# A change to a kernel

A Trainium2 kernel in raw Bass for eight cores. Each change is traced through the code before it is run; then its result is given, and at the end why.

## The inputs

The reference program's inputs, by name, type and shape, before any split over the cores:

~~~text
L0_attn_x: float32 [8, 256, 256]
L0_attn_wq: float32 [256, 2048]
L0_attn_wk: float32 [256, 2048]
L0_attn_wv: float32 [256, 2048]
L0_attn_conv_q: float32 [4, 2048]
L0_attn_conv_k: float32 [4, 2048]
L0_attn_conv_v: float32 [4, 2048]
L0_attn_wfa: float32 [256, 128]
L0_attn_wfb: float32 [128, 16]
L0_attn_wb: float32 [256, 16]
L0_attn_wga: float32 [256, 128]
L0_attn_wgb: float32 [128, 2048]
L0_attn_a_log: float32 [16]
L0_attn_dt_bias: float32 [16]
L0_attn_o_norm_w: float32 [128]
L0_attn_wo: float32 [2048, 256]
L0_attn_ln1_w: float32 [256]
L0_attn_ln2_w: float32 [256]
L0_attn_w_gate: float32 [256, 1024]
L0_attn_w_up: float32 [256, 1024]
L0_attn_w_down: float32 [1024, 256]
L0_ffn_router_w: float32 [256, 8]
L0_ffn_Wa: float32 [8, 256, 128]
L0_ffn_Wb: float32 [8, 128, 256]
~~~

## The kernel

This version passes the check below. Parts that the changes do not touch are left out, as marked.

~~~python
from contextlib import ExitStack
import concourse.bass as bass
from concourse import mybir
F32 = mybir.dt.float32
F32R = mybir.dt.float32r
U32 = mybir.dt.uint32
ALU = mybir.AluOpType
ACT = mybir.ActivationFunctionType
AX = mybir.AxisListType
LOG_EXP = "natural_log_exp_and_others"
SILU = "silu_and_others"
CORES = 8
P = 128
T, D = 256, 256
KT = D // P
TT_ = T // P
H, DH = 16, 128
TAPS = 4
# ... lines 19 to 23 left out
PER = 2
UNITS = H // PER
CH = PER * TT_
# ... lines 27 to 29 left out
SUB = 32
SUBS = P // SUB
BATCH = 2
BATCHES = UNITS // BATCH
POOL_SUMS = 6
INVERT_STEPS = 10
SHARE = (0, 0, 9, 11)
ROUND_STEPS = ((2, 7, 0, 0), (0, 3, 2, 2), (0, 1, 3, 0))
FAR_BATCH = 2
PIECES = 8
PIECE = KT * INNER // PIECES
BLOCKS = BATCH * CH * SUBS
# ... lines 42 to 47 stand in the diff
def wait(eng, sem, value):
    if value > 0:
        eng.wait_ge(sem, value)
def spread(ap, shape, axis=2):
    return ap.unsqueeze(axis).to_broadcast(shape)
# ... lines 53 to 65 left out
class Steps:
    def __init__(self, sem):
        self.sem, self.count = sem, 0
    def next(self):
        self.count += 1
        return self.sem, 1
    def wait(self, eng):
        eng.wait_ge(self.sem, self.count)
def three_products(nc, out, left, right, halves, first=True, last=True, right_low=None, **more):
    passes = [(a, b, k) for a, b in ((0, 0), (1, 0), (0, 1)) for k in range(halves)]
    for i, (a, b, k) in enumerate(passes):
# ... lines 77 to 81 left out
def by_chunk(x):
    return x.rearrange("p (c i) -> p c i", c=CH)
def half(ap, second):
    return ap.rearrange("p (b c) i -> p b c i", c=TT_)[:, :, second, :]
def by_tile(bank):
    return bank[:].rearrange("p (t d) -> p t d", t=TT_)
def allocate(nc, ctx):
    def sb(name, shape, dt=F32):
        place[name] = -(-nc.sbuf_base // 32) * 32
        return ctx.enter_context(nc.sbuf_tensor(name, shape, dt))
# ... lines 92 to 111 left out
    g.both = sb("both", [P, TT_])
# ... lines 113 to 126 left out
    g.z = sb("z", [P, TT_, H])
    g.zb = sb("zb", [P, TT_, H])
    g.az = sb("az", [P, TT_, H])
    g.ez = sb("ez", [P, TT_, H])
    g.lz = sb("lz", [P, TT_, H])
    g.ezb = sb("ezb", [P, TT_, H])
    g.softplus = sb("softplus", [P, TT_, H])
    g.decay = sb("decay", [P, H, TT_])
    g.ezb1 = sb("ezb1", [P, TT_, H])
# ... lines 136 to 138 left out
    g.rk = sb("u_rk", [P, UNITS * CH])
    g.cs = sb("u_cs", [P, UNITS * CH])
# ... lines 141 to 147 stand in the diff
    g.ident = sb("ident", [P, P])
    g.ident_r = sb("ident_r", [P, P], F32R)
    g.upto = sb("upto", [P, P])
    g.after = sb("after", [P, P])
# ... lines 152 to 156 left out
    g.onorm = sb("onorm", [P, 1])
# ... lines 158 to 160 left out
    g.gT = room[:].rearrange("p (u n) -> p u n", u=UNITS)
    g.router = sb("router", [P, KT, NE])
    room = sb("projections_or_mlp", [P, WSLOTS * 3 * KT * PER * DH])
# ... lines 164 to 167 left out
    g.wgb = sb("wgb", [LOW, WSLOTS, PER * DH])
    g.wo = sb("wo", [P, OSLOTS, PER, D])
    g.wfa = sb("wfa", [P, KT, LOW])
    g.wga = sb("wga", [P, KT, LOW])
    g.wfb = sb("wfb", [LOW, H])
    g.wbeta = sb("wbeta", [P, KT, H])
    g.a_log = sb("a_log", [P, H])
    g.ea = sb("ea", [P, H])
    g.dtb = sb("dtb", [P, H])
    g.conv_rows = sb("conv_rows", [TAPS * H, 3, P])
    g.taps = sb("conv_taps", [P, 3 * TAPS, H])
# ... lines 179 to 187 left out
    g.gateT = sb("gateT", [LOW, T])
    g.topi = sb("topi", [P, TT_, NE], U32)
# ... lines 190 to 195 stand in the diff
    g.conv = [sb(f"conv{c}", [P, N]) for c in range(3)]
    g.qT = sb("qT", [P, UNITS, N])
    g.kT = sb("kT", [P, UNITS, N])
    g.vT = sb("vT", [P, UNITS, N])
    g.Pt = sb("Pt", [P, UNITS, CH, P])
    g.Lt = sb("Lt", [P, UNITS, CH, P])
    g.Kd = sb("Kd", [P, UNITS, PER, DH])
# ... lines 203 to 209 left out
    g.F1 = sb("F1", [P, CH, SUB])
    g.F2 = sb("F2", [P, CH, 2 * SUB])
# ... lines 212 to 219 stand in the diff
    g.wo_lo = rounded("wo_lo", "wo", 0, [P, OSLOTS, PER, D])
    g.second = g.hc[0]
    g.act_g = g.conv[0:2]
    g.act_m = g.hc
    g.act_hi = [rounded(f"act_hi{i}", "vT", i * N, [P, N]) for i in range(2)]
    g.act_lo = [rounded(f"act_lo{i}", "vT", (2 + i) * N, [P, N]) for i in range(2)]
# ... lines 226 to 231 left out
    g.wa_parts = [rounded("wa_hi", "kT", 0, [P, KT, NE, RANK]), rounded("wa_lo", low, 0, [P, KT, NE, RANK])]
    g.wb_parts = [rounded("wb_hi", "kT", size, [P, NE, D]), rounded("wb_lo", low, size, [P, NE, D])]
    g.first_hidden = [x[:] for x in (g.hc[0], g.hc[1], g.conv[0], g.conv[1])]
    g.xn_parts = [rounded(f"xnT_{part}", "qT", i * N, [P, KT, T]) for i, part in enumerate(("hi", "lo"))]
    g.hidden = [[rounded(f"hidden{p}_hi", "qT", (2 + p) * N, [P, N]),
                 rounded(f"hidden{p}_lo", "vT", (UNITS // 2 + p) * N, [P, N])] for p in range(PAIRS)]
    g.bank = [ctx.enter_context(nc.psum_tensor(f"bank{i}", [P, N], F32)) for i in range(8)]
# ... lines 239 to 256 left out
        last = nc.vector.bn_stats(stats[:, t, :], x[:, t, :])
# ... lines 258 to 261 left out
        last = nc.vector.bn_aggr(mv[:, t, :], stats[:, t, :])
    last.then_inc(S(who + "_mv"), 1)
def expert_parts(g, p, second):
    if second:
# ... lines 266 to 271 left out
def norm_vector(nc, dve, g, S, n, x):
    stats_vector(nc, dve, g, S, n, x, "f", g.f_stats, g.f_mv)
    dve.wait_ge(S("rstd"), n + 1)
    for t in range(TT_):
        nc.vector.tensor_scalar(g.xn[:, t, :], x[:, t, :], g.f_mv[:, t, 0:1], g.rstd[:, t:t + 1], ALU.subtract,
                                ALU.mult).then_inc(S("xn"), 1)
    nc.vector.tensor_tensor(g.q1[:], g.f_mv[:, :, 1], g.rstd[:], ALU.mult).then_inc(*g.v.next())
    g.v.wait(dve)
    nc.vector.tensor_tensor(g.q2[:], g.q1[:], g.rstd[:], ALU.mult).then_inc(*g.v.next())
    g.v.wait(dve)
    nc.vector.tensor_scalar(g.q3[:], g.q2[:], float(D), 1e-24, ALU.mult, ALU.max).then_inc(S("q3"), 1)
def router_vector(nc, dve, g, S, n):
# ... lines 284 to 289 left out
        last = nc.vector.max(g.top[:, t, :], g.logits[:, t, :])
# ... lines 291 to 295 left out
        last = nc.vector.max_index(g.topi[:, t, :], g.top[:, t, :], g.logits[:, t, :])
# ... lines 297 to 310 left out
    nc.vector.tensor_tensor(g.hits[:], g.hit0[:], g.hit1[:], ALU.add).then_inc(*g.v.next())
    g.v.wait(dve)
    dve.wait_ge(S("ex"), n + 1)
    nc.vector.tensor_tensor(g.chosen[:], g.ex[:], g.hits[:], ALU.mult).then_inc(*g.v.next())
    g.v.wait(dve)
    nc.vector.tensor_reduce(g.total[:], g.chosen[:], AX.X, ALU.add).then_inc(*g.v.next())
# ... lines 317 to 323 left out
def weigh(nc, dve, g, S, n, e, x, out):
    dve.wait_ge(S("down"), n * NE + e + 1)
    for t in range(TT_):
        if e > 0:
            dve.wait_ge(S("weighed"), (n * NE + e - 1) * TT_ + t + 1)
        nc.vector.scalar_tensor_tensor(
            out=out[:, t, :], in0=down_bank(g, n, e)[:, t * D:(t + 1) * D], scalar=g.comb[:, t, e:e + 1],
            in1=(x if e == 0 else out)[:, t, :], op0=ALU.mult, op1=ALU.add).then_inc(S("weighed"), 1)
# ... lines 332 to 352 left out
        last = nc.vector.tensor_copy(g.taps[:, c * TAPS:(c + 1) * TAPS, :],
                                     g.bank[7][:, c * TAPS * H:(c + 1) * TAPS * H].rearrange("p (t h) -> p t h", t=TAPS))
    last.then_inc(S("taps_T"), 1)
def norm_scalar(nc, act, g, S, n):
# ... lines 357 to 359 left out
    nc.scalar.activation(g.rstd[:], g.lnv[:], ACT.Exp, scale=-0.5).then_inc(S("rstd"), 1)
def length_scalar(nc, act, g, S, n):
    act.wait_ge(S("q3"), n + 1)
    nc.scalar.activation(g.lnq[:], g.q3[:], ACT.Ln, scale=float(2 ** 40)).then_inc(*g.a.next())
    g.a.wait(act)
    nc.scalar.activation(g.rn[:], g.lnq[:], ACT.Exp, scale=-0.5, bias=13.862943611198906).then_inc(S("rn"), 1)
def router_scalar(nc, act, g, S, n):
    act.wait_ge(S("diff2"), n + 1)
    nc.scalar.activation(g.ex[:], g.diff2[:], ACT.Exp).then_inc(S("ex"), 1)
def first_scalar(nc, act, g, S):
    def hidden(p):
        act.wait_ge(S("up"), p + 1)
        nc.scalar.activation(g.first_hidden[p], g.bank[2 + p % 2][:], ACT.Copy).then_inc(S("hc"), 1)
    norm_scalar(nc, act, g, S, 0)
    act.wait_ge(S("xT"), 1)
    nc.scalar.activation(g.xnT[:, 0, :], g.bank[XT_BANKS[0]][:, 0:T], ACT.Copy).then_inc(S("xn_hi"), 1)
# ... lines 376 to 380 left out
def second_scalar(nc, act, g, S):
    norm_scalar(nc, act, g, S, 1)
    act.wait_ge(S("xT"), KT + 1)
    nc.scalar.activation(g.xn_parts[0].rearrange("p k t -> p (k t)"), g.bank[0][:], ACT.Copy).then_inc(S("xn_hi"), 1)
    length_scalar(nc, act, g, S, 1)
    def hidden(p):
# ... lines 387 to 389 left out
        nc.scalar.activation(g.hidden[p][0], g.bank[2 + p % 2][:], ACT.Copy).then_inc(S("hc"), 1)
# ... lines 391 to 480 left out
        for second in range(2):
# ... lines 482 to 490 left out
def gates_vector(nc, dve, g, S):
    for t in range(TT_):
        dve.wait_ge(S("weighed"), (NE - 1) * TT_ + t + 1)
        last = nc.vector.bn_stats(g.a_stats[:, t, :], g.x1[:, t, :])
# ... lines 495 to 498 left out
        last = nc.vector.bn_aggr(g.a_mv[:, t, :], g.a_stats[:, t, :])
    last.then_inc(S("a_mv"), 1)
    dve.wait_ge(S("both"), 1)
    for t in range(TT_):
        nc.vector.tensor_scalar(g.xn[:, t, :], g.x1[:, t, :], g.a_mv[:, t, 0:1], g.both[:, t:t + 1],
                                ALU.subtract, ALU.mult).then_inc(S("hid"), 1)
# ... lines 505 to 512 left out
    nc.vector.tensor_tensor(g.z[:], g.bank[4][:, 0:TT_ * H].rearrange("p (t h) -> p t h", t=TT_),
                            spread(g.dtb[:, :], [P, TT_, H], 1), ALU.add).then_inc(S("z"), 1)
    nc.vector.tensor_scalar(g.zb[:], g.bank[4][:, TT_ * H:2 * TT_ * H].rearrange("p (t h) -> p t h", t=TT_), -1.0, 80.0,
                            ALU.mult, ALU.min).then_inc(S("zb"), 1)
# ... lines 517 to 524 left out
def beta_vector(nc, dve, g, S):
    dve.wait_ge(S("ezb"), 1)
    nc.vector.tensor_scalar(g.ezb1[:], g.ezb[:], 1.0, None, ALU.add).then_inc(*g.v.next())
    g.v.wait(dve)
    nc.vector.reciprocal(g.beta[:].rearrange("p h t -> p t h"), g.ezb1[:]).then_inc(S("beta"), 1)
    dve.wait_ge(S("eg"), 1)
    nc.vector.tensor_scalar(g.neg_eg[:], g.eg[:], -1.0, None, ALU.mult)
def gates_scalar(nc, act, g, S):
    act.wait_ge(S("a_mv"), 1)
    nc.scalar.activation(g.lnr[:], g.a_mv[:, :, 1], ACT.Ln, scale=1.0 + EPS, bias=EPS * LN_EPS).then_inc(*g.a.next())
    g.a.wait(act)
    nc.scalar.activation(g.both[:], g.lnr[:], ACT.Exp, scale=-0.5).then_inc(S("both"), 1)
    nc.scalar.activation(g.lnv2[:], g.a_mv[:, :, 1], ACT.Ln, bias=LN_EPS).then_inc(*g.a.next())
    g.a.wait(act)
    nc.scalar.activation(g.rstd2[:], g.lnv2[:], ACT.Exp, scale=-0.5).then_inc(S("rstd2"), 1)
    act.wait_ge(S("small_in"), SMALL_LOADS * 16)
    nc.scalar.activation(g.ea[:], g.a_log[:], ACT.Exp).then_inc(S("ea"), 1)
    act.wait_ge(S("hidT"), 1)
    for k in range(KT):
        last = nc.scalar.activation(g.hT[:, k, :], g.bank[0][:, k * T:(k + 1) * T], ACT.Copy, scale=g.ln1[:, k:k + 1])
    last.then_inc(S("hT"), 1)
    act.wait_ge(S("low"), 1)
    nc.scalar.activation(g.fa[:], g.bank[6][:, 0:T], ACT.Copy).then_inc(S("fa"), 1)
def gate_functions(nc, act, g, S):
# ... lines 549 to 551 left out
    nc.scalar.activation(g.ez[:], g.az[:], ACT.Exp, scale=-1.0).then_inc(*g.a.next())
# ... lines 553 to 555 left out
    nc.scalar.activation(g.ezb[:], g.zb[:], ACT.Exp).then_inc(S("ezb"), 1)
def warm(nc, g, products, bank=7):
    for _ in range(products):
        nc.tensor.matmul(g.bank[bank][:, 0:P], g.ident[:], g.ident[:], start=True, stop=True)
def taps_tensor(nc, pe, g, S):
    pe.wait_ge(S("conv_in"), 48)
    for c in range(3):
        last = nc.tensor.transpose(g.bank[7][:, c * TAPS * H:(c + 1) * TAPS * H], g.conv_rows[:, c, :],
                                   g.ident[0:TAPS * H, 0:TAPS * H])
    last.then_inc(S("conv_T"), 1)
def gates_tensor(nc, pe, g, S):
    pe.wait_ge(S("taps_T"), 1)
    warm(nc, g, 18)
    for k in range(KT):
        for t in range(TT_):
            pe.wait_ge(S("hid"), t + 1)
            last = nc.tensor.transpose(g.bank[0][:, k * T + t * P:k * T + (t + 1) * P], g.xn[:, t, k * P:(k + 1) * P],
                                       g.ident[:])
# ... lines 574 to 577 left out
    for w, bank in ((g.wfa, 6), (g.wga, 5)):
# ... lines 579 to 581 left out
def gate_products(nc, pe, g, S):
    for t in range(TT_):
        for k in range(KT):
            nc.tensor.matmul(g.bank[4][:, (TT_ + t) * H:(TT_ + t + 1) * H], g.hT[:, k, t * P:(t + 1) * P],
                             g.wbeta[:, k, :], start=(k == 0), stop=(k == KT - 1))
    pe.wait_ge(S("fa"), 1)
    for t in range(TT_):
        last = nc.tensor.matmul(g.bank[4][:, t * H:(t + 1) * H], g.fa[:, t * P:(t + 1) * P], g.wfb[:], start=True,
                                stop=True)
    last.then_inc(S("gates"), 1)
# ... lines 592 to 597 stand in the diff
        pe.wait_ge(S("gateT"), 1)
        pe.wait_ge(S("taps_T"), 1)
    pe.wait_ge(S("gm"), u + 1)
    wait(pe, S("Pt"), u - 1)
    bank = g.bank[6 + u % 2]
# ... lines 603 to 608 left out
def turn_inverses(nc, pe, g, S, u):
    pe.wait_ge(S(f"y_in{u % YSLOTS}"), (u // YSLOTS + 1) * 16 * SUBS)
    wait(pe, S("Y"), u)
    for c in range(CH):
        last = nc.tensor.transpose(g.bank[1][:, c * P:(c + 1) * P], g.Y[u % YSLOTS][:, c, :], g.ident[:])
    last.then_inc(S("YT"), 1)
def merge_pairs(nc, pe, g, S, a):
    pe.wait_ge(S("TT"), a + 1)
    for c in range(CH):
        for q in (0, 2):
            last = nc.tensor.matmul(g.bank[1][sub(q + 1), c * SUB:(c + 1) * SUB], g.Lt[sub(q), a, c, sub(q + 1)],
                                    g.TT[sub(q), c, sub(q)], start=True, stop=True,
                                    tile_position=(q * SUB, (q + 1) * SUB))
    last.then_inc(S("F"), 1)
def turn_values(nc, pe, g, S, a):
    wait(pe, S("Vn"), a)
    for j in range(CH):
        last = nc.tensor.transpose(g.bank[0][:, j * P:(j + 1) * P], g.vT[:, a, j * P:(j + 1) * P], g.ident[:])
    last.then_inc(S("VT"), 1)
# ... lines 628 to 634 left out
        last = nc.tensor.matmul(bM[sub(1), (CH + c) * SUB:(CH + c + 1) * SUB], Y[sub(1), c, sub(1)],
                                g.F1[sub(1), c, :], start=True, stop=True, tile_position=(SUB, SUB))
# ... lines 637 to 640 left out
        last = nc.tensor.matmul(g.bank[1][LOW_HALF, c * 2 * SUB:(c + 1) * 2 * SUB], g.Lt[UP, a, c, LOW_HALF],
                                g.TT[UP, c, UP], start=True, stop=True, tile_position=(0, 2 * SUB))
# ... lines 643 to 646 left out
        last = nc.tensor.matmul(g.bank[1][UP, c * 2 * SUB:(c + 1) * 2 * SUB], g.F2[LOW_HALF, c, :],
                                g.Y[a % YSLOTS][LOW_HALF, c, LOW_HALF], start=True, stop=True,
                                tile_position=(2 * SUB, 0))
    last.then_inc(S("X'"), 1)
def copy_inverses(nc, act, g, S, u):
    act.wait_ge(S("YT"), u + 1)
    wait(act, S("F'"), u)
    nc.scalar.activation(g.TT[:], by_chunk(g.bank[1][:]), ACT.Copy).then_inc(S("TT"), 1)
# ... lines 655 to 657 left out
        last = nc.scalar.activation(g.F1[sub(q)], g.bank[1][sub(q), 0:CH * SUB].rearrange("p (c i) -> p c i", c=CH),
                                    ACT.Copy)
    last.then_inc(S("F1"), 1)
def copy_merged(nc, act, g, S, a):
# ... lines 662 to 665 left out
    nc.scalar.activation(g.TT[sub(1), :, sub(0)],
                         g.bank[1][sub(1), CH * SUB:2 * CH * SUB].rearrange("p (c i) -> p c i", c=CH),
                         ACT.Copy, scale=-1.0).then_inc(S("merged"), 1)
def copy_lower_half(nc, act, g, S, a):
    act.wait_ge(S("F'"), a + 1)
    nc.scalar.activation(g.F2[LOW_HALF], g.bank[1][LOW_HALF, 0:CH * 2 * SUB].rearrange("p (c i) -> p c i", c=CH),
                         ACT.Copy).then_inc(S("F2"), 1)
# ... lines 673 to 677 left out
def cols(u):
    return slice(u * CH, (u + 1) * CH)
# ... lines 680 to 682 left out
def front_vector(nc, dve, g, S):
# ... lines 684 to 697 left out
    def norm_sums(u):
        dve.wait_ge(S("k2"), u + 1)
        nc.vector.tensor_scalar(g.ssq[:, cols(u)], g.k2[:, cols(u)], EPS, None, ALU.add).then_inc(S("ssq"), 1)
    def norm_inverse(u):
        dve.wait_ge(S("ssq"), u + 1)
        nc.vector.reciprocal(g.rk[:, cols(u)], g.ssq[:, cols(u)]).then_inc(*g.v.next())
    def norm_beta(u):
        g.v.wait(dve)
        nc.vector.tensor_tensor(g.cs[:, cols(u)], g.rk[:, cols(u)],
                                g.beta[:].rearrange("p h t -> p (h t)")[:, cols(u)], ALU.mult).then_inc(*g.v.next())
    def lower(u):
        dve.wait_ge(S("KK"), u + 1)
        g.v.wait(dve)
        dve.wait_ge(S("Pt"), u + 1)
# ... lines 712 to 716 left out
    def scores(u):
        dve.wait_ge(S("KQ"), u + 1)
        dve.wait_ge(S("Kd"), u + 1)
        dve.wait_ge(S("Lt"), u + 1)
        nc.vector.tensor_tensor(g.Pt[:, u], by_chunk(g.bank[6][:]), g.Pt[:, u], ALU.mult).then_inc(S("QK"), 1)
# ... lines 722 to 726 left out
    for r in range(1, UNITS + 1):
# ... lines 728 to 744 left out
        if front:
            tap(r, 2, 0)
            tap(r, 2, 1)
            if r >= POOL_SUMS:
                dve.wait_ge(S("taps"), taps_done(r, 2))
                nc.vector.tensor_tensor(g.conv[2][:], g.conv[2][:], g.second[:], ALU.add).then_inc(S("v_sum"), 1)
def front_scalar(nc, act, g, S):
    def tap(u, c):
        act.wait_ge(S("qkv"), 3 * u + c + 1)
        wait(act, S("qkv_silu"), 3 * (u - 1) + c + 1)
        for s, room in ((0, g.conv[c]), (1, g.second))[:TAPS - VECTOR_TAPS[c]]:
# ... lines 756 to 758 left out
            for hh in range(PER):
                at = hh * T
                last = nc.scalar.activation(room[:, at + s:at + T], g.bank[c][:, at:at + T - s], ACT.Copy,
                                            scale=g.taps[:, c * TAPS + TAPS - 1 - s, u * PER + hh:u * PER + hh + 1])
        last.then_inc(S("tap"), 1)
    def silu(u, c):
# ... lines 765 to 768 left out
        nc.scalar.activation((g.qT, g.kT, g.vT)[c][:, u, :], g.conv[c][:], ACT.Silu).then_inc(S("qkv_silu"), 1)
    def squares(u, bank, ready, room, sums, done):
        act.wait_ge(S(ready), u + 1)
        for j in range(CH):
            last = nc.scalar.activation(room[:, j, :], bank[:, j * P:(j + 1) * P], ACT.Square,
                                        accum_out=sums[:, u * CH + j:u * CH + j + 1])
        last.then_inc(S(done), 1)
    def keys(u):
        act.wait_ge(S("Pt"), u + 1)
        for i in range(PER):
            j = i * TT_
            last = nc.scalar.activation(g.Kd[:, u, i, :], g.bank[3][:, j * P:(j + 1) * P], ACT.Copy,
                                        scale=g.Pt[:, u, j, P - 1:P])
        last.then_inc(S("Kd"), 1)
    def decays(u):
        act.wait_ge(S("D"), u + 1)
        nc.scalar.activation(g.Pt[:, u], by_chunk(g.bank[6 + u % 2][:]), ACT.Exp).then_inc(S("Pt"), 1)
    def square_room(u):
        return by_chunk(g.gT[:, u, :]) if u < UNITS - 1 else by_chunk(g.conv[2][:])
    def gate(u):
        act.wait_ge(S("gate"), u + 1)
        wait(act, S("q2s"), u + (u < UNITS - 1))
        nc.scalar.activation(g.gT[:, u, :], g.bank[7][:], ACT.Silu).then_inc(S("gT"), 1)
    act.wait_ge(S("taps_T"), 1)
    tap(0, 0)
    gate_functions(nc, act, g, S)
# ... lines 795 to 800 stand in the diff
    nc.scalar.preload_act_table_set(SILU)
    act.wait_ge(S("down"), NE)
# ... lines 803 to 831 left out
def front_tensor(nc, pe, g, S):
    def project(u, c):
        pe.wait_ge(S(f"unit_in{u % WSLOTS}"), (u // WSLOTS + 1) * 64)
        wait(pe, S("taps"), taps_done(u - 1, c))
        for hh in range(PER):
            for k in range(KT):
                last = nc.tensor.matmul(g.bank[c][:, hh * T:(hh + 1) * T],
                                        g.wqkv[:, u % WSLOTS, c, k, hh * DH:(hh + 1) * DH], g.hT[:, k, :],
                                        start=(k == 0), stop=(k == KT - 1))
        last.then_inc(S("qkv"), 1)
    def turn(u, bank, x, name):
        for j in range(CH):
            last = nc.tensor.transpose(bank[:, j * P:(j + 1) * P], x[:, u, j * P:(j + 1) * P], g.ident[:])
        last.then_inc(S(name), 1)
    def products(u, bank, x, name):
        for j in range(CH):
            at = slice(j * P, (j + 1) * P)
            last = nc.tensor.matmul(bank[:, at], g.kT[:, u, at], x[:, u, at], start=True, stop=True)
        last.then_inc(S(name), 1)
    def gate(u):
        wait(pe, S("gT"), u)
        for hh in range(PER):
            last = nc.tensor.matmul(g.bank[7][:, hh * T:(hh + 1) * T], g.wgb[:, u % WSLOTS, hh * DH:(hh + 1) * DH],
# ... lines 855 to 863 left out
    for r in range(1, UNITS + 1):
# ... lines 865 to 872 left out
        turn(u, g.bank[3], g.kT, "KT")
        wait(pe, S("Lt"), u)
        products(u, g.bank[5], g.kT, "KK")
# ... lines 876 to 878 left out
            turn_inverses(nc, pe, g, S, 0)
        if front and r > 1:
# ... lines 881 to 887 stand in the diff
        wait(pe, S("QK"), u)
        if u == 0:
            pe.wait_ge(S("Pt"), UNITS)
        products(u, g.bank[6], g.qT, "KQ")
        if not front:
            turn_values(nc, pe, g, S, 0)
# ... lines 894 to 910 left out
def invert(eng, ops, own, outer, g, S, z, j):
# ... lines 912 to 919 left out
    wait(eng, own.sem, own.count)
    ops.tensor_tensor(terms, spread(Lb[:, j, j + 1:], shape, 1), spread(Y[:, 0:width, j], shape), ALU.mult
# ... lines 922 to 924 left out
SPLIT_UNITS = UNITS - 2
def back_vector(nc, dve, g, S):
    turns = [(z, j) for z in range(BATCHES) for j in range(SHARE[z])]
    steps = Steps(S("vector_inv"))
    def some_steps(r, part):
        if r < len(ROUND_STEPS):
            for _ in range(min(ROUND_STEPS[r][part], len(turns))):
                invert(dve, nc.vector, steps, g.outer[1], g, S, *turns.pop(0))
    def add_projected(p, hh):
        dve.wait_ge(S("proj"), p + 1 + (hh if p == UNITS - 1 else 0))
        dve.wait_ge(S("fo"), p + 1)
        wait(dve, S("added"), p * PER + hh)
        for t in range(TT_):
            j = hh * TT_ + t
            last = nc.vector.scalar_tensor_tensor(
                out=g.res[:, t, :], in0=g.bank[6 + hh][:, t * D:(t + 1) * D],
                scalar=g.fo[:, p * CH + j:p * CH + j + 1], in1=g.res[:, t, :], op0=ALU.mult, op1=ALU.add)
            if t == TT_ - 1 or (p, hh) == (UNITS - 1, PER - 1):
# ... lines 943 to 948 stand in the diff
            nc.vector.tensor_tensor(half(g.U[b % 2], 0), half(by_chunk(g.bank[2][:]), 0),
                                    spread(g.cs[:, cols(b)].rearrange("p (b c) -> p b c", c=TT_)[:, :, 0],
                                           [P, PER, DH]), ALU.mult).then_inc(S("U0"), 1)
        if 0 <= p < UNITS:
# ... lines 953 to 965 stand in the diff
            dve.wait_ge(S("nk"), 1)
            wait(dve, S("W1"), a - 1)
            nc.vector.tensor_tensor(g.Vn[a % 2], by_chunk(g.bank[0][:]),
                                    spread(g.nk[:, cols(a)], [P, CH, DH]), ALU.mult).then_inc(S("Vn"), 1)
        some_steps(r, 1)
        if 0 <= b < UNITS:
            dve.wait_ge(S("KS"), b + 1)
            for j in (1, 3):
                last = nc.vector.scalar_tensor_tensor(
                    out=g.Vn[b % 2][:, j, :], in0=g.bank[3][:, j * DH:(j + 1) * DH],
                    scalar=g.neg_eg[:, b * CH + j:b * CH + j + 1], in1=g.Vn[b % 2][:, j, :], op0=ALU.mult, op1=ALU.add)
            last.then_inc(S("R1"), 1)
        if 0 <= o < SPLIT_UNITS:
# ... lines 979 to 981 left out
        if 0 <= b < UNITS:
            dve.wait_ge(S("W1"), b + 1)
            nc.vector.tensor_tensor(half(g.U[b % 2], 1), half(by_chunk(g.bank[2][:]), 1),
                                    spread(g.cs[:, cols(b)].rearrange("p (b c) -> p b c", c=TT_)[:, :, 1],
                                           [P, PER, DH]), ALU.mult).then_inc(S("U1"), 1)
# ... lines 987 to 993 stand in the diff
        if r == 0:
            dve.wait_ge(S("q2s"), UNITS)
            nc.vector.tensor_scalar(g.cq[:], g.q2sum[:], EPS, float(DH) * EPS, ALU.add, ALU.mult).then_inc(S("cq"), 1)
        some_steps(r, 2)
        if 0 <= b < SPLIT_UNITS:
# ... lines 999 to 1010 stand in the diff
    act.wait_ge(S("ssq"), UNITS)
    nc.scalar.activation(g.lnk[:], g.ssq[:], ACT.Ln).then_inc(*g.a.next())
    g.a.wait(act)
    nc.scalar.activation(g.nk[:], g.lnk[:], ACT.Exp, scale=0.5).then_inc(S("nk"), 1)
# ... lines 1015 to 1020 stand in the diff
            copy_merged(nc, act, g, S, a)
        if 0 <= b < UNITS:
            act.wait_ge(S("S"), b + 1)
            nc.scalar.activation(g.St[:], half(by_chunk(g.bank[2][:]), 1), ACT.Copy).then_inc(S("St"), 1)
        if a < UNITS:
            copy_lower_half(nc, act, g, S, a)
# ... lines 1027 to 1049 stand in the diff
            copy_inverses(nc, act, g, S, a + 1)
        if 0 <= o < UNITS:
            act.wait_ge(S("eo"), o + 1)
            nc.scalar.activation(g.lno[:, cols(o)], g.eo[:, cols(o)], ACT.Ln).then_inc(*g.a.next())
            g.a.wait(act)
            nc.scalar.activation(g.fo[:, cols(o)], g.lno[:, cols(o)], ACT.Exp, scale=-0.5).then_inc(S("fo"), 1)
def back_tensor(nc, pe, g, S):
    bW, bS, bO = g.bank[2], g.bank[3], g.bank[4]
    def project(o, hh):
        pe.wait_ge(S(f"wo_in{o % OSLOTS}"), (o // OSLOTS + 1) * 16)
        pe.wait_ge(S("OG"), o + 1)
        wait(pe, S("added"), (o - 1) * PER + hh + 1 if o else 0)
        if o == 0:
            pe.wait_ge(S("gT"), UNITS)
            pe.wait_ge(S("QK"), UNITS)
        if o < SPLIT_UNITS:
            pe.wait_ge(S("split_low"), 2 * o + 2)
        for t in range(TT_):
            j = hh * TT_ + t
            out = g.bank[6 + hh][:, t * D:(t + 1) * D]
            if o < SPLIT_UNITS:
                last = three_products(nc, out, lambda part, k: g.og_parts[part][:, o, j * P:(j + 1) * P],
                                      lambda part, k: (g.wo_hi[:, o], g.wo_lo[:, o % OSLOTS])[part][:, hh, :], 1)
            else:
                last = nc.tensor.matmul(out, g.OG[:, j * P:(j + 1) * P], g.wo[:, o % OSLOTS, hh, :], start=True,
# ... lines 1075 to 1080 stand in the diff
        merge, carry, read = a < UNITS, 0 <= b < UNITS, 0 <= o < UNITS
        if carry:
            Yb, Vn, U = g.Y[b % YSLOTS], g.Vn[b % 2], g.U[b % 2]
            pe.wait_ge(S("Y"), b + 1)
            pe.wait_ge(S("Vn"), b + 1)
            wait(pe, S("U1"), b)
# ... lines 1087 to 1101 stand in the diff
        if carry:
            pe.wait_ge(S("U0"), b + 1)
            for i, j in enumerate((0, 2)):
                last = nc.tensor.matmul(bW[:, (j + 1) * DH:(j + 2) * DH], g.Kd[:, b, i, :], U[:, j, :], start=True,
                                        stop=True)
            last.then_inc(S("S"), 1)
        if merge:
            merge_halves(nc, pe, g, S, a)
        if r == 1:
            warm(nc, g, 1)
# ... lines 1112 to 1126 stand in the diff
            project(o, 0)
        if carry:
            pe.wait_ge(S("R1"), b + 1)
            for j in (1, 3):
                last = nc.tensor.matmul(bW[:, j * DH:(j + 1) * DH], Yb[:, j, :], Vn[:, j, :], start=True, stop=True)
            last.then_inc(S("W1"), 1)
        if r == UNITS + 1:
# ... lines 1134 to 1149 stand in the diff
        if a + 1 < UNITS:
            turn_inverses(nc, pe, g, S, a + 1)
def mlp_vector(nc, dve, g, S):
    dve.wait_ge(S("rms2"), 1)
    for t in range(TT_):
        last = nc.vector.tensor_scalar(g.xn[:, t, :], g.res[:, t, :], g.rms2[:, t:t + 1], None, ALU.mult)
    last.then_inc(S("h2"), 1)
    nc.vector.tensor_tensor(g.x2[:], g.x1[:], g.res[:], ALU.add).then_inc(S("x12"), 1)
    for k in range(KT):
        dve.wait_ge(S("h2T"), k + 1)
        nc.vector.scalar_tensor_tensor(out=g.h_parts[1][:, k, :], in0=g.bank[(0, 6)[k]][:, 0:T],
                                       scalar=g.ln2[:, k:k + 1], in1=g.h_parts[0][:, k, :].bitcast(F32), op0=ALU.mult, op1=ALU.subtract
                                       ).then_inc(S("h2_lo"), 1)
    for p in range(NM // 2):
        dve.wait_ge(S("silu"), p + 1)
        dve.wait_ge(S("mup"), p + 1)
        nc.vector.tensor_tensor(g.act_m[p % 2][:], g.bank[3 + p % 2][:], g.act_g[p % 2][:], ALU.mult
# ... lines 1167 to 1173 left out
    nc.vector.tensor_tensor(g.x2[:], g.x2[:], by_tile(g.bank[5]), ALU.add).then_inc(S("x2"), 1)
    dve.wait_ge(S("x2"), 1)
def mlp_scalar(nc, act, g, S):
    for t in range(TT_):
        act.wait_ge(S("added"), UNITS * PER + t)
        last = nc.scalar.activation(g.act_g[0][:, t * D:(t + 1) * D], g.res[:, t, :], ACT.Square,
                                    accum_out=g.ms[:, t:t + 1])
    last.then_inc(S("ms"), 1)
    act.wait_ge(S("ms"), 1)
    nc.scalar.activation(g.lnm[:], g.ms[:], ACT.Ln, scale=1.0 / D, bias=EPS).then_inc(*g.a.next())
    g.a.wait(act)
    nc.scalar.activation(g.rms2[:], g.lnm[:], ACT.Exp, scale=-0.5).then_inc(S("rms2"), 1)
    nc.scalar.preload_act_table_set(SILU)
    act.wait_ge(S("h2x"), 1)
    for k in range(KT):
        nc.scalar.activation(g.h_parts[0][:, k, :], g.bank[(0, 6)[k]][:, 0:T], ACT.Copy, scale=g.ln2[:, k:k + 1]
                             ).then_inc(S("h2T"), 1)
    for p in range(NM // 2 + 1):
# ... lines 1192 to 1195 left out
        if p > 0:
            act.wait_ge(S("act_m"), p)
            wait(act, S("mdown"), p - 2)
            nc.scalar.activation(g.act_hi[(p - 1) % 2], g.act_m[(p - 1) % 2][:], ACT.Copy).then_inc(S("act_hi"), 1)
    nc.scalar.preload_act_table_set(LOG_EXP)
def mlp_tensor(nc, pe, g, S):
    pe.wait_ge(S("added"), UNITS * PER + TT_ - 1)
    warm(nc, g, 6)
    pe.wait_ge(S("h2"), 1)
    for k in range(KT):
        for t in range(TT_):
            last = nc.tensor.transpose(g.bank[(0, 6)[k]][:, t * P:(t + 1) * P], g.xn[:, t, k * P:(k + 1) * P], g.ident[:])
    last.then_inc(S("h2x"), 1)
    pe.wait_ge(S("h2T"), KT)
    def up(p):
        for w, bank, sem, used in ((g.gate_parts, 1, "mgate", "silu"), (g.up_parts, 3, "mup", "act_m")):
# ... lines 1212 to 1220 left out
            last.then_inc(S(sem), 1)
# ... lines 1222 to 1255 left out
def program(nc, d):
    with ExitStack() as ctx:
        S = Semaphores(nc, ctx)
# ... lines 1259 to 1263 left out
        def _(sp):
# ... lines 1265 to 1269 left out
            for dst, src in ((g.a_log, d["a_log"]), (g.dtb, d["dt_bias"])):
                sp.dma_start(dst[:], src.rearrange("(a h) -> a h", a=1).to_broadcast([P, H])).then_inc(S("small_in"), 16)
# ... lines 1272 to 1275 left out
            sp.dma_start(g.onorm[:], d["o_norm_w"].rearrange("(p a) -> p a", a=1)).then_inc(S("small_in"), 16)
            for c, src in enumerate((d["conv_q"], d["conv_k"], d["conv_v"])):
                sp.dma_start(g.conv_rows[:, c, :], src.rearrange("t (h p) -> (t h) p", p=P)).then_inc(S("conv_in"), 16)
            def load_front(u):
                n = slice(u * PER * DH, (u + 1) * PER * DH)
                for c, w in enumerate((d["wq"], d["wk"], d["wv"])):
                    sp.dma_start(g.wqkv[:, u % WSLOTS, c], w[:, n].rearrange("(k p) n -> p k n", p=P)
                                 ).then_inc(S(f"unit_in{u % WSLOTS}"), 16)
            def load_gate(u):
                sp.dma_start(g.wgb[:, u % WSLOTS, :], d["wgb"][:, u * PER * DH:(u + 1) * PER * DH]
                             ).then_inc(S(f"unit_in{u % WSLOTS}"), 16)
            def load_out(u):
                sp.dma_start(g.wo[:, u % OSLOTS], d["wo"][u * PER * DH:(u + 1) * PER * DH, :].rearrange(
# ... lines 1289 to 1293 left out
                load_out(u)
            shape = "(z s i c r) x -> z s i c r x"
# ... lines 1296 to 1301 stand in the diff
                    sp.dma_start(Ld[u // BATCH, s, u % BATCH].rearrange("c r x -> r c x"),
                                 g.Lt[s * SUB:(s + 1) * SUB, u, :, s * SUB:(s + 1) * SUB]
# ... lines 1304 to 1329 left out
                sp.wait_ge(S("gate"), u - WSLOTS + 1)
                load_gate(u)
# ... lines 1332 to 1341 stand in the diff
                    blocks_in(u // BATCH)
                if u == 5:
# ... lines 1344 to 1364 left out
            sp.wait_ge(S("OG"), UNITS)
# ... lines 1366 to 1371 left out
        def _(pool):
            nc.gpsimd.memset(g.ident[:], 0.0).then_inc(*g.p.next())
            nc.gpsimd.memset(g.upto[:], 1.0).then_inc(*g.p.next())
# ... lines 1375 to 1377 left out
            nc.gpsimd.affine_select(out=g.ident[:], in_=g.ident[:], compare_op=ALU.not_equal, fill=1.0, base=0,
                                    pattern=[[-1, P]], channel_multiplier=1).then_inc(S("masks"), 1)
            nc.gpsimd.affine_select(out=g.upto[:], in_=g.upto[:], compare_op=ALU.is_ge, fill=0.0, base=0,
# ... lines 1381 to 1393 left out
                                        ).then_inc(*g.p.next())
            g.p.wait(pool)
# ... lines 1396 to 1407 stand in the diff
            pool.wait_ge(S("down"), NE)
            nc.gpsimd.memset(g.second[:].rearrange("p (h t) -> p h t", h=PER)[:, :, 0:1], 0.0
# ... lines 1410 to 1414 left out
            turns = [(z, j) for z in range(BATCHES) for j in range(SHARE[z], SUB - 1)]
            steps = Steps(S("inv"))
            for u in range(1, POOL_SUMS):
                if u >= 3:
                    for z, j in turns[:INVERT_STEPS]:
# ... lines 1420 to 1426 stand in the diff
            second_pool(nc, pool, g, S)
        @block.vector
# ... lines 1429 to 1460 left out
def ffn_masks(nc, dve, g, S):
# ... lines 1462 to 1464 left out
    nc.vector.tensor_copy(g.ident_r[:], g.ident[:]).then_inc(S("masks_r"), 1)
# ... lines 1466 to 1468 left out
def kernel(**inputs):
# ... lines 1470 to 1474 left out
    shared, dram = {}, {}
    for pre, names in (("L0_attn_", _INS), ("L0_ffn_", _FFN_INS)):
        for name in names:
            a = _np.ascontiguousarray(inputs[pre + name])
            shared[f"in_{name}_dram"] = a
            dram[name] = nc.dram_tensor(f"in_{name}_dram", a.shape, _mybir.dt.from_np(a.dtype),
                                        kind="ExternalInput").ap()
# ... lines 1482 to 1487 stand in the diff
    r = _run(nc, [{**shared, "in_x_dram": x[b]} for b in range(CORES)], core_ids=list(range(CORES)))
    return _np.stack([r.results[b]["out_dram"] for b in range(CORES)])
~~~

## The check

Each version is built for the chip and then run in the instruction-level simulator with its race detector on. The run must end, and the outputs must be finite and agree with the reference within bounds. A version can fail by a data race, a semaphore race, a deadlock, NaN or inf, wrong values, a read of memory that it has not written, or a refusal by the build. The simulator fills memory that was never written with NaN and refuses most reads of bytes that still belong to an earlier tile.

## Change 1, to the kernel above

~~~diff
--- before.py
+++ after.py
@@ -42,6 +42,8 @@
 SETS = P // BLOCKS
 WIDE = SUB // SETS
 YSLOTS = 4
+EGB = 2
+LATE_GROWN = (14, 28, 46)
 EPS = 1e-6
 LN_EPS = 1e-5
 FAR = -30720.0
@@ -141,7 +143,6 @@
     g.cq = sb("u_cq", [P, UNITS * CH])
     g.lnk = sb("u_lnk", [P, UNITS * CH])
     g.nk = sb("u_nk", [P, UNITS * CH])
-    g.so = sb("u_so", [P, UNITS * CH])
     g.eo = sb("u_eo", [P, UNITS * CH])
     g.lno = sb("u_lno", [P, UNITS * CH])
     g.fo = sb("u_fo", [P, UNITS * CH])
@@ -190,6 +191,7 @@
     g.hc = [sb(f"hc{i}", [P, N]) for i in range(2)]
     g.beta = sb("beta", [P, H, TT_])
     g.eg = sb("eg", [P, H * TT_])
+    g.eg_rows = sb("eg_rows", [H * TT_, P])
     g.neg_eg = sb("neg_eg", [P, H * TT_])
     room = sb("masked_decays", [P, GM * N])
     g.gm = [by_chunk(room[:, i * N:(i + 1) * N]) for i in range(GM)]
@@ -212,8 +214,7 @@
     g.Vn = [by_chunk(x[:]) for x in g.hc]
     g.U = [by_chunk(x[:]) for x in g.conv[0:2]]
     g.St = sb("St", [P, PER, DH])
-    g.QS = sb("QS", [P, CH, DH])
-    g.O = by_chunk(g.conv[2][:])
+    g.egb = sb("egb", [P, EGB, PER, P])
     g.OG = g.xnT[:].rearrange("p k t -> p (k t)")
     g.og_parts = [rounded("og_hi", "experts_or_gates", 0, [P, UNITS, N]), rounded("og_lo", "Pt", 0, [P, UNITS, N])]
     g.wo_hi = rounded("wo_hi", "qT", 0, [P, UNITS, PER, D])
@@ -592,6 +593,8 @@
 def decay_sums(nc, pe, g, S):
     pe.wait_ge(S("g"), 1)
     nc.tensor.matmul(g.bank[4][:, P:P + H * TT_], g.upto[:], g.decay[:].rearrange("p h t -> p (h t)"), start=True,
+                     stop=True)
+    nc.tensor.matmul(g.bank[4][0:H * TT_, 2 * P:3 * P], g.decay[:].rearrange("p h t -> p (h t)"), g.upto[:], start=True,
                      stop=True).then_inc(S("sums"), 1)
 def decay_matrix(nc, pe, g, S, u):
     if u == 0:
@@ -795,6 +798,7 @@
     tap(0, 1)
     act.wait_ge(S("sums"), 1)
     nc.scalar.activation(g.eg[:], g.bank[4][:, P:P + H * TT_], ACT.Exp).then_inc(S("eg"), 1)
+    nc.scalar.activation(g.eg_rows[:], g.bank[4][0:H * TT_, 2 * P:3 * P], ACT.Exp).then_inc(S("eg_rows"), 1)
     tap(0, 2)
     for u in range(UNITS):
         decays(u)
@@ -881,7 +885,7 @@
             project(r, 1)
         wait(pe, S("q2s"), u)
         if u == 0:
-            pe.wait_ge(S("eg"), 1)
+            pe.wait_ge(S("eg_rows"), 1)
         turn(u, g.bank[4], g.qT, "QT")
         if not front:
             merge_pairs(nc, pe, g, S, 0)
@@ -943,6 +947,13 @@
                 last.then_inc(S("added"), 1)
     for r in range(UNITS + 3):
         a, b, o, p = r, r - 1, r - 2, r - 3
+        if 0 <= o < UNITS:
+            dve.wait_ge(S("Om"), o + 1)
+            dve.wait_ge(S("gT"), o + 1)
+            wait(dve, S("proj"), o)
+            nc.vector.scalar_tensor_tensor(out=g.bank[5][:] if o < SPLIT_UNITS else g.OG, in0=g.bank[4][:],
+                                           scalar=g.onorm[:, 0:1], in1=g.gT[:, o, :], op0=ALU.mult, op1=ALU.mult
+                                           ).then_inc(S("OG"), 1)
         if 0 <= b < UNITS:
             dve.wait_ge(S("W0"), b + 1)
             wait(dve, S("Om"), b - 1)
@@ -953,13 +964,6 @@
             add_projected(p, 0)
             if o != UNITS - 1:
                 add_projected(p, 1)
-        if 0 <= o < UNITS:
-            dve.wait_ge(S("OT"), o + 1)
-            dve.wait_ge(S("gT"), o + 1)
-            wait(dve, S("proj"), o)
-            nc.vector.scalar_tensor_tensor(out=g.bank[5][:] if o < SPLIT_UNITS else g.OG, in0=g.bank[5][:],
-                                           scalar=g.onorm[:, 0:1], in1=g.gT[:, o, :], op0=ALU.mult, op1=ALU.mult
-                                           ).then_inc(S("OG"), 1)
         some_steps(r, 0)
         if a < UNITS:
             dve.wait_ge(S("VT"), a + 1)
@@ -987,7 +991,7 @@
         if 0 <= o < UNITS:
             dve.wait_ge(S("so"), o + 1)
             dve.wait_ge(S("cq"), 1)
-            nc.vector.scalar_tensor_tensor(out=g.eo[:, cols(o)], in0=g.so[:, cols(o)], scalar=1.0 / DH,
+            nc.vector.scalar_tensor_tensor(out=g.eo[:, cols(o)], in0=g.bank[3][:, 0:CH], scalar=1.0 / DH,
                                            in1=g.cq[:, cols(o)], op0=ALU.mult, op1=ALU.add).then_inc(S("eo"), 1)
         if o == UNITS - 1:
             add_projected(p, 1)
@@ -999,12 +1003,6 @@
             dve.wait_ge(S("split_high"), 2 * b + 1)
             nc.vector.tensor_tensor(g.wo_lo[:, b % OSLOTS], g.wo[:, b % OSLOTS], g.wo_hi[:, b].bitcast(F32), ALU.subtract
                                     ).then_inc(S("split_low"), 1)
-        if 0 <= b < UNITS:
-            dve.wait_ge(S("Om"), b + 1)
-            dve.wait_ge(S("QSo"), b + 1)
-            wait(dve, S("OT"), b)
-            wait(dve, S("so"), b)
-            nc.vector.tensor_tensor(g.O, by_chunk(g.bank[4][:]), g.QS[:], ALU.add).then_inc(S("O"), 1)
         some_steps(r, 3)
 def key_lengths(nc, act, g, S):
     nc.scalar.preload_act_table_set(LOG_EXP)
@@ -1015,6 +1013,9 @@
 def back_scalar(nc, act, g, S):
     for r in range(1, UNITS + 2):
         a, b, o = r, r - 1, r - 2
+        if 0 <= o < UNITS:
+            act.wait_ge(S("OG"), o + 1)
+            nc.scalar.activation(g.vT[:, o, :], g.bank[4][:], ACT.Square).then_inc(S("squared"), 1)
         if a < UNITS:
             copy_pairs(nc, act, g, S, a)
         if a < UNITS:
@@ -1027,23 +1028,10 @@
         if 0 <= o < SPLIT_UNITS:
             act.wait_ge(S("OG"), o + 1)
             nc.scalar.activation(g.og_parts[0][:, o, :], g.bank[5][:], ACT.Copy).then_inc(S("split_high"), 1)
-        if 0 <= o < UNITS:
-            act.wait_ge(S("O"), o + 1)
-            for j in range(CH):
-                last = nc.scalar.activation(g.vT[:, o, j * P:(j + 1) * P], g.O[:, j, :], ACT.Square,
-                                            accum_out=g.so[:, o * CH + j:o * CH + j + 1])
-            last.then_inc(S("so"), 1)
-        if 0 <= b < UNITS:
-            act.wait_ge(S("QSm"), b + 1)
-            wait(act, S("O"), b)
-            act.wait_ge(S("QS_blank"), 1)
-            for j in (1, 3):
-                last = nc.scalar.activation(g.QS[:, j, :], g.bank[4][:, j * DH:(j + 1) * DH], ACT.Copy,
-                                            scale=g.eg[:, b * CH + j:b * CH + j + 1])
-            last.then_inc(S("QSo"), 1)
         if a < UNITS:
             copy_halves(nc, act, g, S, a)
         if 0 <= b < SPLIT_UNITS:
+            act.wait_ge(S("QSm"), b + 1)
             act.wait_ge(S(f"wo_in{b % OSLOTS}"), (b // OSLOTS + 1) * 16)
             nc.scalar.activation(g.wo_hi[:, b], g.wo[:, b % OSLOTS], ACT.Copy).then_inc(S("split_high"), 1)
         if a + 1 < UNITS:
@@ -1075,6 +1063,13 @@
                                         stop=True)
         if hh == PER - 1 or o == UNITS - 1:
             last.then_inc(S("proj"), 1)
+    def square_sums(o):
+        pe.wait_ge(S("squared"), o + 1)
+        wait(pe, S("eo"), o)
+        for j in range(CH):
+            last = nc.tensor.matmul(bS[:, j:j + 1], g.vT[:, o, j * P:(j + 1) * P], g.upto[:, P - 1:P], start=True,
+                                    stop=True)
+        last.then_inc(S("so"), 1)
     turn_inverses(nc, pe, g, S, 1)
     for r in range(1, UNITS + 2):
         a, b, o = r, r - 1, r - 2
@@ -1087,15 +1082,12 @@
             for j in (0, 2):
                 last = nc.tensor.matmul(bW[:, j * DH:(j + 1) * DH], Yb[:, j, :], Vn[:, j, :], start=True, stop=True)
             last.then_inc(S("W0"), 1)
-        if read:
-            pe.wait_ge(S("O"), o + 1)
-            wait(pe, S("OG"), o)
-            for j in range(CH):
-                last = nc.tensor.transpose(g.bank[5][:, j * P:(j + 1) * P], g.O[:, j, :], g.ident[:])
-            last.then_inc(S("OT"), 1)
         if merge:
+            turn_values(nc, pe, g, S, a)
             merge_pairs(nc, pe, g, S, a)
-            turn_values(nc, pe, g, S, a)
+        if read and r <= UNITS:
+            square_sums(o)
+        if merge:
             finish_pairs(nc, pe, g, S, a)
         if r == 1:
             warm(nc, g, 2)
@@ -1112,15 +1104,20 @@
         if carry:
             pe.wait_ge(S("St"), b + 1)
             wait(pe, S("R1"), b)
-            wait(pe, S("O"), b)
             if b == 0:
                 pe.wait_ge(S("Kd"), UNITS)
                 pe.wait_ge(S("q2s"), UNITS)
-            for x, bank, sem in ((g.kT, bS, "KS"), (g.qT, bO, "QSm")):
-                for i, j in enumerate((1, 3)):
-                    last = nc.tensor.matmul(bank[:, j * DH:(j + 1) * DH], x[:, b, j * P:(j + 1) * P], g.St[:, i, :],
-                                            start=True, stop=True)
-                last.then_inc(S(sem), 1)
+            for i, j in enumerate((1, 3)):
+                last = nc.tensor.matmul(bS[:, j * DH:(j + 1) * DH], g.kT[:, b, j * P:(j + 1) * P], g.St[:, i, :],
+                                        start=True, stop=True)
+            last.then_inc(S("KS"), 1)
+            pe.wait_ge(S("qg"), b + 1)
+            wait(pe, S("OG"), b)
+            wait(pe, S("squared"), b)
+            for i, j in enumerate((1, 3)):
+                last = nc.tensor.matmul(bO[:, j * P:(j + 1) * P], g.St[:, i, :], g.qT[:, b, j * P:(j + 1) * P],
+                                        start=(i == 0), stop=False, skip_group_check=True)
+            last.then_inc(S("QSm"), 1)
         if merge:
             finish_halves(nc, pe, g, S, a)
         if r == UNITS:
@@ -1134,16 +1131,18 @@
             warm(nc, g, 4, 0)
         if read and r != UNITS:
             project(o, 0)
+            if r > UNITS:
+                square_sums(o)
             project(o, 1)
         if r == 1:
             warm(nc, g, 1)
         if carry:
             pe.wait_ge(S("U1"), b + 1)
-            pe.wait_ge(S("QSo"), b + 1)
             if b == 0:
                 pe.wait_ge(S("QK"), UNITS)
             for j in range(CH):
-                last = nc.tensor.matmul(bO[:, j * DH:(j + 1) * DH], g.Pt[:, b, j, :], U[:, j, :], start=True, stop=True)
+                last = nc.tensor.matmul(bO[:, j * P:(j + 1) * P], U[:, j, :], g.Pt[:, b, j, :], start=False, stop=True,
+                                        skip_group_check=True)
             last.then_inc(S("Om"), 1)
         if r == UNITS:
             project(o, 1)
@@ -1296,6 +1295,15 @@
             size = dict(z=BATCHES, s=SUBS, i=BATCH, c=CH, r=SUB)
             Ld, Yd = (x.rearrange(shape, **size) for x in (d["l_dram"], d["y_dram"]))
             l_flat, y_flat = (x.rearrange("(z b r) x -> z b r x", z=BATCHES, r=SUB) for x in (d["l_dram"], d["y_dram"]))
+            def growth_out():
+                sp.wait_ge(S("eg_rows"), 1)
+                sp.dma_start(d["e_dram"], g.eg_rows[:]).then_inc(S("eg_out"), 16)
+            last_chunks = d["e_dram"].rearrange("(a h t) p -> a h t p", a=1, t=TT_)[:, :, 1, :]
+            def growth_in(u):
+                sp.wait_ge(S("eg_out"), 16)
+                wait(sp, S("qg"), u - EGB + 1)
+                sp.dma_start(g.egb[:, u % EGB], last_chunks[:, u * PER:(u + 1) * PER].to_broadcast([P, PER, P])
+                             ).then_inc(S(f"eg_in{u % EGB}"), 16)
             def blocks_out(u):
                 sp.wait_ge(S("Lt"), u + 1)
                 for s in range(SUBS):
@@ -1332,10 +1340,15 @@
             def load_next_out(u):
                 sp.wait_ge(S("proj"), u - OSLOTS + 1)
                 load_out(u)
+            growth_out()
+            for u in range(EGB):
+                growth_in(u)
             for u in range(UNITS):
                 if u + WSLOTS < UNITS:
                     load_next_front(u + WSLOTS)
                 blocks_out(u)
+                if u >= EGB:
+                    growth_in(u)
                 if u == 5:
                     inverses_out(0)
                 if u % BATCH == BATCH - 1 and u < UNITS - 1:
@@ -1396,12 +1409,16 @@
             for x in g.Y:
                 last = nc.gpsimd.memset(x[:], 0.0)
             last.then_inc(S("blank"), 1)
-            nc.gpsimd.memset(g.QS[:], 0.0).then_inc(S("QS_blank"), 1)
             def masked_decays(u):
                 wait(pool, S("D"), u - GM + 1)
                 nc.gpsimd.tensor_tensor(g.gm[u % GM], spread(g.upto[:, :], [P, CH, P], 1),
                                         spread(g.decay[:].rearrange("p h t -> p (h t)")[:, cols(u)], [P, CH, P]),
                                         ALU.mult).then_inc(S("gm"), 1)
+            def grown_queries(u):
+                pool.wait_ge(S("KQ"), u + 1)
+                pool.wait_ge(S(f"eg_in{u % EGB}"), (u // EGB + 1) * 16)
+                second = g.qT[:, u].rearrange("p (h t i) -> p h t i", h=PER, t=TT_)[:, :, 1, :]
+                nc.gpsimd.tensor_tensor(second, second, g.egb[:, u % EGB], ALU.mult).then_inc(S("qg"), 1)
             def sum_v(u):
                 pool.wait_ge(S("taps"), taps_done(u, 2))
                 nc.gpsimd.tensor_tensor(g.conv[2][:], g.conv[2][:], g.second[:], ALU.add).then_inc(S("v_sum"), 1)
@@ -1420,7 +1437,10 @@
                         invert(pool, nc.gpsimd, steps, g.outer[0], g, S, z, j)
                     turns = turns[INVERT_STEPS:]
                 sum_v(u)
-            for z, j in turns:
+                grown_queries(u - 1)
+            for i, (z, j) in enumerate(turns):
+                if i in LATE_GROWN:
+                    grown_queries(POOL_SUMS - 1 + LATE_GROWN.index(i))
                 invert(pool, nc.gpsimd, steps, g.outer[0], g, S, z, j)
             split_mlp(nc, pool, g, S)
             pool.wait_ge(S("KS"), UNITS)
@@ -1482,6 +1502,7 @@
     x = _np.ascontiguousarray(inputs["L0_attn_x"])
     dram["x"] = nc.dram_tensor("in_x_dram", (T, D), F32, kind="ExternalInput").ap()
     dram["out"] = nc.dram_tensor("out_dram", (T, D), F32, kind="ExternalOutput").ap()
+    dram["e_dram"] = nc.dram_tensor("e_dram", (H * TT_, P), F32).ap()
     for name in ("l_dram", "y_dram"):
         dram[name] = nc.dram_tensor(name, (BATCHES * BLOCKS * SUB, SUB), F32).ap()
     program(nc, dram)
~~~

### Trace

1. The diff in order.
- Constants `EGB = 2` and `LATE_GROWN`.
- `u_so` removed. `eg_rows` [32,128] and `egb` [128,2,2,128] added. `QS` and `g.O` (a view of `conv[2]`) removed.
- `decay_sums`: a second product into bank 4, partitions 0:32, columns 256:384.
- ACT: `eg_rows` Exp, semaphore `eg_rows`. PE: the `QT` turn waits for it.
- DVE: `OG` moved to the head of the round, reading bank 4. `eo` reads bank 3 columns 0:4. The `O` sum removed.
- ACT: `squared`, a Square of bank 4 into `vT[o]`, at the head of the round. The old squares and the QS copies removed. `wo_hi` gains a `QSm` wait.
- PE: `square_sums` into bank 3. `OT` removed. `turn_values` moved before `merge_pairs`. `QSm` and `Om` form one transposed accumulation in bank 4.
- SP: `growth_out`/`growth_in` through `e_dram`, with `eg_out`, `eg_in0`, `eg_in1`.
- Pool: QS memset removed, `grown_queries` added (semaphore `qg`).
- `e_dram` [32,128] declared.

2. Space and names. Added: 512 B + 2048 B. Removed: 2048 B + 128 B. Growth is 384 B per partition; the total cannot be formed from the printed lines. `e_dram` is declared without a kind, like `l_dram`.

3. Decay sums. The first product gives out[i, ht]. The new one has `decay` as stationary and `upto` as moving, so out[ht, i] is its transpose, 32×128. Its start flag clears written-bits of bank 4 in quadrant 0 but no data (PSUM page of the Trainium skill), so columns 128:160 keep the first result. The increment sits on the second product; TensorE matmuls complete in program order. ACT reads both, and `pe.wait_ge(S("eg_rows"), 1)` covers both reads, since ACT is strict FIFO and `eg_rows` follows `eg`. That guards the overwrite of bank 4 by `QT`.

4. Growth DMAs. `growth_out` waits for `eg_rows`; `growth_in` waits for `eg_out` at 16, so DRAM is written before it is read. The view `(a h t) p` taken at t=1 gives [1,16,128]; the unit slice [1,2,128] broadcasts to [128,2,128], matching `egb[:, slot]`. Slot reuse: u=2 waits for `qg` ≥ 1 (unit 0 consumed), u=7 for `qg` ≥ 6 (unit 5 consumed, same slot 1). Pool waits on `eg_in` are 16, 16, 32, 32, ... 64, 64, with one DMA in flight per semaphore. No wait can be met by the wrong increment.

5. Can SP and Pool block each other? Pool iteration u does `sum_v(u)` and then `grown_queries(u-1)`, which needs `KQ` ≥ u, from PE front round u. That round needs nothing from `sum_v(u+1)`. SP trip 2 needs `qg` 1 (after `sum_v(1)`); trip 4 needs `qg` 3 (Pool trip 3, whose inversions are on batch 0, loaded at SP trip 1); trip 5 needs `qg` 4. `inverses_out(0)` on trip 5 needs all 31 steps of batch 0. Thirty run in trips 3 to 5 and the last is late i=0, after `grown_queries(4)`, whose DMA was issued on SP trip 4. Trip 6 needs `qg` 5 and trip 7 needs `qg` 6, which is late i=14.

6. Late turns: 31+31+22+20 = 104, less 30, is 74. Index 0 is batch 0, 1–31 batch 1, 32–53 batch 2, 54–73 batch 3. Indices 14, 28 and 46 all exist, so units 5, 6 and 7 are grown. Before i=14 only batches 0 and 1 are needed, and batch 1 is loaded on SP trip 3. Index 46 needs the DVE's nine batch-2 steps, which are exactly round 0 (2+7). PE round 6 waits for `qg` 6, but its `Y` for unit 5 already needs all of batch 2. No cycle is found.

7. Scaling in place. Does anything still read the unscaled `qT[u]` second chunks? `QT` precedes `KQ` on PE, and `pool.wait_ge(S("KQ"), u + 1)` covers both. The printed `q2s` wait on the `QT` turn points to squares taken from bank 4. `QSm` waits for `qg` ≥ b+1. Output and both inputs are SBUF with shape [128,2,128], legal for Pool.

8. `wo_hi[:, b]` overlays `qT[b]`. The removed QS copy carried the `QSm` wait, and the new `act.wait_ge(S("QSm"), b + 1)` before the `wo_hi` copy restores it.

9. Accumulation in bank 4. j=1 has start=True: bits of the whole bank clear, then its columns are set. j=3 without start finds clear bits and overwrites. In `Om`, j=0 and 2 overwrite, while j=1 and 3 add. PE writes between them go to banks 1, 2, 6, 7 on the printed lines. Algebra: St as stationary and scaled qT as moving gives [d, i]; U stationary and Pt moving gives the transpose of the old Pt/U product. That is O transposed, what `OT` used to supply.

10. Bank 4 ownership. `OG(o)` waits for `Om` ≥ o+1; Square waits for `OG` ≥ o+1, so DVE and ACT do not overlap. `QSm(b)` waits for `OG` ≥ b and `squared` ≥ b. At b=0 the printed `q2s` ≥ UNITS covers ACT's front reads. `OG` has one PSUM input, and its fp32 output into bank 5 is legal. Bank 5 reuse is held by `proj` ≥ o, as project(o-1) waited for `split_low` ≥ 2o.

11. Bank 3. Could `square_sums` collide with DVE? For o at round r it waits for `squared`, hence for `OG(o)`, which on the strict-FIFO DVE follows `R1` of round r-1. It also waits for `eo` ≥ o. `KS(b)` comes later and touches columns 128:256 and 384:512; its start clears bits, not data, so the sums at 0:4 survive. `eo(o)` comes after `R1(b)`, which waited for `KS(b)`, so PE is no longer writing there. The next PE write, `square_sums(o+1)`, waits for `eo` ≥ o+1. At r=9 there is no `KS`.

12. Sums. `vT[o]` is [d, i] and `upto[:, 127:128]` is a column of ones (its mask makes inclusive sums), so out[i] = Σd O². `eo` divides by DH as before. Square's overwrite of `vT[o]` follows PE's `turn_values(o)` through `Om` and `OG`.

13. Moved `OG`: deadlock? At r=9, `OG(7)` needs `proj` ≥ 7, from project(6,1) in round 8, needing `added` 12, done in DVE round 8. Then add_projected(6,0) raises `added` to 13, project(7,0) runs, `square_sums(7)` runs, `eo(7)` follows, add_projected(6,1) gives 14 and project(7,1) proceeds. Middle trip r=4: `OG(2)` needs `Om` 3 and `proj` 2, both from PE round 3. Square(2) at ACT's head follows `fo(1)`, which needs `eo(1)` of round 3. Each chain runs backwards in rounds.

14. Removed waits. PE's `O` wait guarded bank 4, which now has explicit waits. The `QSo` wait guarded ACT's reads of bank 4, which are gone. `St` reuse: ACT waits for `S(b)`, issued on PE after `QSm(b-1)`. `turn_values` still has its `Vn` wait, and `merge_pairs` its `TT` wait.

15. Weighing: no fault was found. The riskiest new access is `square_sums` and `eo` sharing bank 3 with `KS`, closed by `wait(pe, S("eo"), o)` and by `eo` standing after `R1`. Remaining doubt is the unprinted lines and the SBUF total. The forecast is a pass.

Verdict before the run: it passes the check (chance of passing: 84 in 100).

### Result

The version passed the check. It also gave the right result on a Trainium2 chip.

## Why change 1 passed

A near version failed with a data race:

~~~text
PsumBankConflict: PSUM bank conflict (core 0): DVE READ(bank4) and the earlier Activation READ(bank4) both use PSUM bank 4, partitions 0-31, and nothing orders them: the earlier instruction is Activation instruction #236 and engine DVE is only synchronized with Activation instructions through #234.
Prior Instruction I-2297 : ACT Activation wait:S[Om]>=1 out=[dt.float32@vT_set:[[4096, 128], [1, 512]]] in=[dt.float32@bank4_set:[[512, 128], [1, 512]], 0, 1, 0] func=ActivationFunctionType.Square  update:S[squared]++1
[cut]
~~~

From that version to this one:

~~~diff
--- before.py
+++ after.py
@@ -1015,5 +1015,5 @@
         a, b, o = r, r - 1, r - 2
         if 0 <= o < UNITS:
-            act.wait_ge(S("Om"), o + 1)
+            act.wait_ge(S("OG"), o + 1)
             nc.scalar.activation(g.vT[:, o, :], g.bank[4][:], ACT.Square).then_inc(S("squared"), 1)
         if a < UNITS:
@@ -1086,5 +1086,5 @@
             turn_values(nc, pe, g, S, a)
             merge_pairs(nc, pe, g, S, a)
-        if read:
+        if read and r <= UNITS:
             square_sums(o)
         if merge:
@@ -1117,5 +1117,5 @@
             for i, j in enumerate((1, 3)):
                 last = nc.tensor.matmul(bO[:, j * P:(j + 1) * P], g.St[:, i, :], g.qT[:, b, j * P:(j + 1) * P],
-                                        start=True, stop=False, skip_group_check=True)
+                                        start=(i == 0), stop=False, skip_group_check=True)
             last.then_inc(S("QSm"), 1)
         if merge:
@@ -1132,4 +1132,6 @@
         if read and r != UNITS:
             project(o, 0)
+            if r > UNITS:
+                square_sums(o)
             project(o, 1)
         if r == 1:
@@ -1140,6 +1142,6 @@
                 pe.wait_ge(S("QK"), UNITS)
             for j in range(CH):
-                last = nc.tensor.matmul(bO[:, j * P:(j + 1) * P], U[:, j, :], g.Pt[:, b, j, :], start=(j % TT_ == 0),
-                                        stop=True, skip_group_check=True)
+                last = nc.tensor.matmul(bO[:, j * P:(j + 1) * P], U[:, j, :], g.Pt[:, b, j, :], start=False, stop=True,
+                                        skip_group_check=True)
             last.then_inc(S("Om"), 1)
         if r == UNITS:
~~~

The version could most easily have broken at bank 4. After `Om`, two engines read the whole bank: DVE for `OG` (`in0=g.bank[4][:]`) and ACT for the Square into `g.vT[:, o, :]`. The PSUM page of the Trainium skill counts two reads by different engines in one bank and quadrant as a collision.

`act.wait_ge(S("OG"), o + 1)` puts the Square after the DVE read. `wait(pe, S("OG"), b)` and `wait(pe, S("squared"), b)` then hold the next `QSm` write until both reads are done.

The near version had `act.wait_ge(S("Om"), o + 1)`. Its message names that Square (`wait:S[Om]>=1`) against a DVE read of bank 4, with DVE synchronized only with Activation instructions through #234 while the Square is #236. The DVE instruction's line is cut; it is likely `OG`, which waits for the same `Om`.

The start flags differ too. In the near version the second `start=True`, and then `start=(j % TT_ == 0)`, would clear the bank's written-bits, so by the same page chunks 1 and 3 would lose the `St` term. The outputs were not compared, because the race came first. Here only the j=1 `QSm` product has start, so `Om` adds onto chunks 1 and 3.

The trace in hindsight. The forecast was right. Step 10 decided it: "Square waits for `OG` ≥ o+1, so DVE and ACT do not overlap" is exactly what the near version lacked. Step 9 closes the start flags. Recounted: 104 turns less 30 leave 74, and `added` 12, 13 and 14 in step 13 agree with the code.

Steps 5 and 6 rest partly on left-out lines (the inverse transfers and the front round), as do step 7 and the b=0 case of step 10 (what `q2s` covers). The result settles the SBUF total left open in step 2 and those orders for the checker. Step 15 named bank 3 as riskiest; the near version failed at bank 4, which step 10 had closed.

To carry over. When a change lets a second engine read a PSUM bank, check that a wait orders the two reads against each other as well as after the matmul. When several accumulation groups are open at once in one quadrant of a bank, also check that no matmul but the first issued there has start.
